# A change to a kernel

A Trainium2 kernel in raw Bass. Each change is traced through the code before it is run; then its result is given, and at the end why.

## The inputs

From the reference program:

~~~python
kernel_name = 'mk_perceiver_d4_seqx_r8_e424c1'
~~~

The reference program's inputs, by name, type and shape:

~~~text
x: float32 [2, 128, 256]
ctx_2048: float32 [2, 2048, 256]
mask_BxS2_ik0: int32 [2, 2048]
mask_Bx1xSxS_fk0: float32 [2, 1, 128, 128]
mask_BxS2_ff1: float32 [2, 2048]
L0_xattn_Wq: float32 [256, 256]
L0_xattn_Wg: float32 [256, 256]
L0_xattn_bg: float32 [256]
L0_xattn_Wkv: float32 [512, 256]
L0_xattn_Wo: float32 [256, 256]
L0_attn_Wq: float32 [256, 256]
L0_attn_bq: float32 [256]
L0_attn_Wk: float32 [256, 256]
L0_attn_bk: float32 [256]
L0_attn_Wv: float32 [256, 256]
L0_attn_bv: float32 [256]
L0_attn_Wo: float32 [256, 256]
L0_attn_bo: float32 [256]
L0_ffn_W1: float32 [1024, 256]
L0_ffn_W2: float32 [256, 1024]
L0_ffn_W3: float32 [1024, 256]
L1_xattn_Wq: float32 [256, 256]
L1_xattn_bq: float32 [256]
L1_xattn_Wk: float32 [256, 256]
L1_xattn_bk: float32 [256]
L1_xattn_Wv: float32 [256, 256]
L1_xattn_bv: float32 [256]
L1_xattn_Wo: float32 [256, 256]
L1_xattn_bo: float32 [256]
L1_xattn_ln_gamma: float32 [256]
L1_xattn_ln_beta: float32 [256]
L1_xattn_residual_scale: float32 []
L1_attn_w_qkv: float32 [256, 6144]
L1_attn_w_o: float32 [2048, 256]
L1_ffn_weight: float32 [256, 256]
L1_ffn_norm_weight: float32 [256]
L2_xattn_Wq: float32 [256, 256]
L2_xattn_Wk: float32 [256, 256]
L2_xattn_Wv: float32 [256, 256]
L2_xattn_Wo: float32 [256, 256]
L2_xattn_gate: float32 [1, 32, 1, 1]
L2_attn_wq_a: float32 [256, 64]
L2_attn_q_a_norm_w: float32 [64]
L2_attn_wq_b: float32 [64, 2048]
L2_attn_wkv_a: float32 [256, 128]
L2_attn_kv_a_norm_w: float32 [64]
L2_attn_wkv_b: float32 [64, 2048]
L2_attn_wo: float32 [1024, 256]
L2_ffn_W_up: float32 [1024, 256]
L2_ffn_b_up: float32 [1024]
L2_ffn_W_down: float32 [128, 1024]
L2_ffn_b_down: float32 [128]
L2_ffn_W_q: float32 [1024, 128]
L2_ffn_keys: float32 [8, 45, 2, 64]
L2_ffn_down_embed: float32 [2048, 128]
L2_ffn_up_embed: float32 [2048, 256]
L3_xattn_Wq: float32 [256, 256]
L3_xattn_bq: float32 [256]
L3_xattn_Wk: float32 [256, 256]
L3_xattn_bk: float32 [256]
L3_xattn_Wv: float32 [256, 256]
L3_xattn_bv: float32 [256]
L3_xattn_Wqf: float32 [64, 16]
L3_xattn_Wkf: float32 [64, 16]
L3_xattn_Wo: float32 [256, 256]
L3_xattn_bo: float32 [256]
L3_attn_Wq: float32 [256, 256]
L3_attn_Wk: float32 [256, 256]
L3_attn_Wv: float32 [256, 256]
L3_attn_Wo: float32 [256, 256]
L3_ffn_gate_w: float32 [256, 64]
L3_ffn_bias: float32 [64]
L3_ffn_w_gate: float32 [64, 256, 96]
L3_ffn_w_up: float32 [64, 256, 96]
L3_ffn_w_down: float32 [64, 96, 256]
L3_ffn_ws_gate: float32 [256, 96]
L3_ffn_ws_up: float32 [256, 96]
L3_ffn_ws_down: float32 [96, 256]
~~~

## The kernel

This version passes the check below. Parts that the changes do not touch are left out, as marked.

~~~python
from contextlib import ExitStack
import numpy as np
import concourse.bass as bass
from concourse import mybir
ALU = mybir.AluOpType
ACT = mybir.ActivationFunctionType
AX = mybir.AxisListType.X
F32 = mybir.dt.float32
BF16 = mybir.dt.bfloat16
I32 = mybir.dt.int32
U32 = mybir.dt.uint32
P = 128
B = 2
D = 256
KC = D // P
T = B * P
S2 = 2048
NT = S2 // P
# ... lines 19 to 93 left out
    def __init__(self, widths):
        self.at, n = {}, 0
        for name, w in widths:
            self.at[name] = (n, w)
            n += w
        self.n = n
# ... lines 100 to 103 left out
    def __init__(self, env, name):
        self.env, self.nc, self.name = env, env.nc, name
        self.stack, self.sems = ExitStack(), []
        self.n = env.layers_begun
        env.layers_begun += 1
    def sb(self, name, shape, dt=F32):
        return self.stack.enter_context(self.nc.sbuf_tensor(f"{self.name}_{name}", shape, dt))
    def bank(self, name):
        return self.stack.enter_context(self.nc.psum_tensor(f"{self.name}_bank_{name}", [P, 512], F32))
    def banks(self, name, n):
        return self.stack.enter_context(self.nc.psum_tensor(f"{self.name}_banks_{name}", [P, n * 512], F32))
    def sem(self, name):
        s = self.nc.alloc_semaphore(f"{self.name}_{name}")
        self.sems.append(s)
        return s
# ... lines 119 to 129 left out
    def close(self):
        self.stack.close()
        self.env.previous_sems = self.sems
class Chain:
    def __init__(self, eng, sem):
        self.eng, self.sem, self.n = eng, sem, 0
# ... lines 136 to 140 left out
    def __init__(self, L, name, n=B):
        self.L, self.n = L, n
        self.sum, self.out = L.sb(f"{name}_plus_eps", [P, n]), L.sb(f"{name}_inv_sqrt", [P, n])
        self.s_sum, self.s_out = L.sem(f"{name}_plus_eps_ready"), L.sem(f"{name}_inv_sqrt_ready")
# ... lines 145 to 152 left out
    def __init__(self, L, bank):
        self.L, self.bank = L, bank
        self.xn = L.sb("xn", [P, B, D])
        self.xT = L.sb("xT", [P, KC, T])
        self.stats = L.sb("ln_stats", [P, B, 6])
        self.mv = L.sb("ln_mv", [P, B, 2])
        self.rstd = InvSqrt(L, "ln_var")
        self.s_norm = L.sem("normed")
        self.s_turn = L.sem("xn_turned")
        self.s_xT = L.sem("xT_ready")
# ... lines 163 to 176 left out
    def tensor(self, pe, idle=0):
        idle_products(self.L, self.bank, idle)
        turn(self.L, pe, self.bank, self.xn, self.s_norm, B, self.s_turn)
# ... lines 180 to 195 left out
class Tail:
    def __init__(self, L, y, bank_t, bank_o, wo, bias=None, ys=B):
        self.L, self.y, self.bank_t, self.bank_o, self.wo, self.bias, self.ys = L, y, bank_t, bank_o, wo, bias, ys
        self.yT = L.sb("yT", [P, KC, T])
        self.s_y = L.sem("y_ready")
        self.s_turn = L.sem("y_turned")
        self.s_yT = L.sem("yT_ready")
        self.s_out = L.sem("out_ready")
    def tensor(self, pe):
        nc = self.L.nc
        turn(self.L, pe, self.bank_t, self.y, self.s_y, self.ys, self.s_turn)
        idle_products(self.L, self.bank_o, 3)
        pe.wait_ge(self.s_yT, 1)
        for b in range(B):
            for k in range(KC):
                i = nc.tensor.matmul(self.bank_o[:, b * D:(b + 1) * D], self.yT[:, k, b * P:(b + 1) * P],
                                     self.wo[:, k * D:(k + 1) * D], start=(k == 0), stop=(k == KC - 1))
        i.then_inc(self.s_out, 1)
    def scalar(self, act):
        act.wait_ge(self.s_turn, 1)
        self.L.nc.scalar.activation(self.yT[:, :, :].rearrange("p k t -> p (k t)"), self.bank_t[:, :],
# ... lines 217 to 227 stand in the diff
        for k in range(KC):
            i = L.nc.tensor.matmul(bank[:, m * cols:(m + 1) * cols], w[:, k, m * P:(m + 1) * P], xT[:, k, :],
                                   start=(k == 0), stop=(k == KC - 1))
    return i
def project(L, bank, w, xT):
# ... lines 233 to 238 left out
class LinearRead:
    VW = P + 1
    def __init__(self, L, banks, qf, y, ys_scale=None):
        self.L, self.banks, self.qf, self.y = L, banks, qf, y
        self.kvd = L.sb("kv_blocks", [P, B, KC, P + 8])
        self.ksum = L.sb("k_sum", [P, B, KC, 1])
        self.z = L.sb("z", [P, B, D // 16])
        self.s_kvd, self.s_att = L.sem("kv_blocks_ready"), L.sem("attended")
    def blocks(self, dve, chain, b):
        nc, const = self.L.nc, self.L.env.const
# ... lines 249 to 254 left out
            i = nc.vector.tensor_scalar(self.kvd[:, b, c, P:P + 8], const("head16"), self.ksum[:, b, c, :], None, ALU.mult)
        i.then_inc(self.s_kvd, 1)
    def tensor(self, pe):
        for b in range(B):
            pe.wait_ge(self.s_kvd, b + 1)
            for c in range(KC):
                i = self.L.nc.tensor.matmul(self.banks[b][:, c * (P + 8):(c + 1) * (P + 8)],
                                            self.qf[:, c, b * P:(b + 1) * P], self.kvd[:, b, c, :], start=True, stop=True)
            i.then_inc(self.s_att, 1)
# ... lines 264 to 274 left out
L0X = Fields([("Wk", KC * D), ("Wq", KC * D), ("Wg", KC * D), ("Wv", KC * D), ("Wo", KC * D), ("bg", D)])
def pack_L0X(i):
    wk, wv = np.split(i["L0_xattn_Wkv"].T, 2, 1)
# ... lines 278 to 280 left out
def layer_L0X(env):
    L = Layer(env, "L0X")
# ... lines 283 to 285 left out
    wk, wv = (w(n).rearrange("p (k n) -> p k n", k=KC) for n in ("Wk", "Wv"))
    VW = LinearRead.VW
    bank_x, bank_q, bank_g = L.bank("xT"), L.bank("q_and_summary1"), L.bank("g_and_summary0")
    bank_k = [L.bank(f"k{j}") for j in range(3)]
    bank_m = [L.bank(f"moments{b}") for b in range(B)]
    bank_s = [bank_g, bank_q]
    head = Head(L, bank_x)
# ... lines 293 to 296 left out
    NB = 3
# ... lines 298 to 303 left out
    read = LinearRead(L, bank_s, qf, y)
    s_chain = L.sem("dve_chain")
    s_q, s_g, s_qmin, s_qexp, s_gt, s_gp, s_qf = (L.sem(n) for n in (
        "q_done", "g_done", "qmin_ready", "qexp_ready", "gate_tanh", "gpre_ready", "q_features"))
    s_k, s_kmin, s_kexp, s_kf, s_ks = (L.sem(n) for n in ("k_done", "kmin_ready", "kexp_ready", "k_features", "k_summed"))
# ... lines 309 to 313 left out
    env.prefetch(L, "L0A")
    block = env.block
    @block.sync
    def _(sp):
        L.begin(sp)
        for j in range(B * 4):
            sp.dma_start(tokens[:, j, :, :].rearrange("p t d -> p (t d)"), env.dram["L0X_tokens"][j]).then_inc(s_tok[j], 16)
# ... lines 321 to 326 stand in the diff
        def keys(i):
            b, t = pairs[i]
            if i == 0:
                pe.wait_ge(env.s_first, 32)
            else:
                env.wait_context(pe, b, 2 * t // 4 * 4)
            if i >= 3:
                pe.wait_ge(s_kf, i - 2)
            for u in range(2):
                for k in range(KC):
                    m = nc.tensor.matmul(bank_k[i % 3][:, u * D:(u + 1) * D], env.ctx(k, b, 2 * t + u), wk[:, k, :],
                                         start=(k == 0), stop=(k == KC - 1))
            m.then_inc(s_k, 1)
# ... lines 340 to 366 left out
        env.wait_weights(pe, "L0X")
        pe.wait_ge(head.s_xT, 1)
        project_T(L, bank_q, wq, head.xT).then_inc(s_q, 1)
        project(L, bank_g, wg, head.xT).then_inc(s_g, 1)
        for i in range(N):
            if i + 2 < N:
                keys(i + 2)
            moments(i)
            if i == NP + 1:
                pe.wait_ge(s_gt, 1)
                summary(0)
# ... lines 378 to 383 stand in the diff
        L.begin(pool)
        pool.wait_ge(env.s_consts, 16)
# ... lines 386 to 388 left out
    def _(act):
# ... lines 390 to 405 left out
        for i in range(1, N):
            exp_k(i)
# ... lines 408 to 413 stand in the diff
        L.begin(dve)
        chain = Chain(dve, s_chain)
        def k_min(i):
            dve.wait_ge(s_k, i + 1)
            if i >= NB:
                dve.wait_ge(s_kexp, i - NB + 1)
            nc.vector.tensor_scalar(kmin[:, i % NB, :], bank_k[i % 3][:, :], 0.0, None, ALU.min).then_inc(s_kmin, 1)
# ... lines 421 to 468 left out
L0A = Fields([("Wq", KC * D), ("Wk", KC * D), ("Wv", KC * D), ("Wo", KC * D), ("bq", KC), ("bk", D), ("bv", D), ("bo", D)])
# ... lines 470 to 472 left out
def layer_L0A(env):
    L = Layer(env, "L0A")
    nc, w = env.nc, env.weights("L0A")
    wq, wk, wv = (w(n).rearrange("p (k n) -> p k n", k=KC) for n in ("Wq", "Wk", "Wv"))
# ... lines 477 to 482 stand in the diff
    qf, kf = L.sb("q_feature", [P, KC, T]), L.sb("k_feature", [P, B, D])
    vo = L.sb("v_ones", [P, B, KC, VW])
    read = LinearRead(L, bank_s, qf, y)
    s_chain, s_q, s_k, s_v, s_kv, s_sum = (L.sem(n) for n in
                                           ("dve_chain", "q_done", "k_done", "v_done", "k_and_v_ready", "summary_done"))
# ... lines 488 to 492 left out
        env.issue_prefetch(sp)
    @block.tensor
# ... lines 495 to 501 stand in the diff
        project_T(L, bank_q, wq, head.xT).then_inc(s_q, 1)
        pe.wait_ge(s_kv, 1)
        for b in range(B):
            for c in range(KC):
# ... lines 506 to 523 stand in the diff
        chain = Chain(dve, s_chain)
        nc.vector.memset(vo[:, :, :, P:VW], 1.0)
        head.vector(dve, chain)
        dve.wait_ge(s_k, 1)
        env.wait_weights(dve, "L0A")
        chain(nc.vector.tensor_tensor(kf[:, :, :], bank_k[:, :].rearrange("p (b n) -> p b n", b=B),
                                      w("bk").unsqueeze(1).to_broadcast([P, B, D]), ALU.add))
        nc.vector.tensor_scalar(kf[:, :, :], kf[:, :, :], 0.0, env.const("decay"), ALU.max, ALU.mult)
        dve.wait_ge(s_v, 1)
# ... lines 533 to 536 left out
        dve.wait_ge(s_q, 1)
# ... lines 538 to 541 left out
        qd = qf[:, :, :].rearrange("p c (b t) -> p (c b) t", b=B)
# ... lines 543 to 551 left out
HC = HID // P
L0F = Fields([("W1", KC * HID), ("W3", KC * HID), ("W2", HC * D)])
def pack_L0F(i):
    return [tiles(i["L0_ffn_W1"].T), tiles(i["L0_ffn_W3"].T), tiles(i["L0_ffn_W2"].T)]
def layer_L0F(env):
# ... lines 557 to 565 stand in the diff
    s_chain, s_w, s_wc, s_fly, s_g, s_u, s_e, s_h, s_o = (L.sem(n) for n in (
        "dve_chain", "w2_rows_done", "w2_copied", "butterfly_step", "gate_done", "up_done", "tanh_ready", "hidden_ready", "out_done"))
    JOBS = HC // 2
    env.prefetch(L, "L1X")
# ... lines 570 to 575 left out
    def _(pe):
        L.begin(pe)
        env.wait_weights(pe, "L0F")
        for j in range(JOBS):
            if j >= 2:
                pe.wait_ge(s_wc, j - 1)
            nc.tensor.matmul(bank_w[j % 2][:, :], env.const("hadamard"), w("W2")[:, j * 512:(j + 1) * 512],
                             start=True, stop=True).then_inc(s_w, 1)
        head.tensor(pe)
        pe.wait_ge(head.s_xT, 1)
        for j in range(JOBS):
            if j >= 2:
                pe.wait_ge(s_h, j - 1)
            for wt, bank, s in ((w1, bank_g, s_g), (w3, bank_u, s_u)):
                for m in range(2):
                    for k in range(KC):
                        at = (2 * j + m) * P
# ... lines 593 to 605 stand in the diff
        head.gpsimd(pool)
        L.clear_previous(pool)
        pool.wait_ge(s_wc, JOBS)
        src, dst = wa, wb
        for n, half in enumerate((1, 2, 4)):
# ... lines 611 to 620 left out
    def _(act):
        L.begin(act)
        for j in range(JOBS):
            act.wait_ge(s_w, j + 1)
            nc.scalar.activation(wa[:, 2 * j:2 * j + 2, :].rearrange("p a d -> p (a d)"), bank_w[j % 2][:, :], ACT.Copy,
                                 scale=0.5 * HID ** -0.5).then_inc(s_wc, 1)
            if j == 1:
                head.scalar(act)
        for j in range(JOBS):
            act.wait_ge(s_g, j + 1)
# ... lines 631 to 636 stand in the diff
        chain = Chain(dve, s_chain)
        head.vector(dve, chain)
        for j in range(JOBS):
# ... lines 640 to 645 left out
        dve.wait_ge(s_o, 1)
        x = env.x[:, :, :].rearrange("p b d -> p (b d)")
        nc.vector.tensor_tensor(x, x, bank_o[:, :], ALU.add).then_inc(env.s_layer, 1)
    L.close()
L1X = Fields([("Wq", KC * D), ("Wk", KC * D), ("Wv", KC * D), ("Wo", KC * D), ("bq", KC), ("bk", KC), ("bv", D),
              ("bo", D), ("gamma", D), ("beta", D), ("rs", 1)])
def pack_L1X(i):
    p = "L1_xattn_"
# ... lines 654 to 659 stand in the diff
    wq, wk, wv = (w(n).rearrange("p (k n) -> p k n", k=KC) for n in ("Wq", "Wk", "Wv"))
    NH, HD, CLIP = 16, 16, 50.0
    VW = HD + 1
    NPAIR = 3
# ... lines 664 to 678 stand in the diff
    oT = L.sb("readT", [P, 4 * P])
    rden = L.sb("inv_den", [P, B, NH])
# ... lines 681 to 701 stand in the diff
        L.begin(sp)
        sp.dma_start(mask_i[:, :], env.dram["L1X_mask"]).then_inc(s_mask, 16)
        env.issue_prefetch(sp)
# ... lines 705 to 729 stand in the diff
                pe.wait_ge(s_cl, 2 * n - 1)
            for c in range(KC):
                for r in range(4):
                    lo, at = 32 * r, (r % 2) * 512 + c * 2 * P
                    rhs = qd[lo:lo + 32, c, b, 2 * r:2 * r + 2, :].rearrange("p h t -> p (h t)")
                    i = nc.tensor.matmul(pair_s[(2 * n + r // 2) % NPAIR][:, at:at + 2 * P],
# ... lines 736 to 738 left out
        def read(u):
            b, t, half = u // per, u % per // 2, u % 2
            pe.wait_ge(s_p, u + 1)
            if half == 0 and t % 2 == 0:
                pe.wait_ge(s_vc, b * NV + t // 2 + 1)
            if b and u == b * per:
                pe.wait_ge(s_oc, b)
            for c in range(KC):
                for j in range(4):
# ... lines 748 to 752 left out
                    if c == KC - 1:
                        i.then_inc(s_o, 1)
        def turn_read(b):
            pe.wait_ge(s_oc, b + 1)
            if b:
                pe.wait_ge(tail.s_y, b)
# ... lines 759 to 799 stand in the diff
                read(2 * n - 2)
        for u in range(HALVES - 3, HALVES):
# ... lines 802 to 804 left out
    @block.gpsimd
    def _(pool):
# ... lines 807 to 832 stand in the diff
            act.wait_ge(s_cl, u + 1)
            if u >= NP:
                act.wait_ge(s_o, 4 * (u - NP + 1))
# ... lines 836 to 842 stand in the diff
        tail.scalar(act)
    @block.vector
# ... lines 845 to 863 stand in the diff
        nc.vector.tensor_scalar(drop[:, :], keep[:, :], -1.0, CLIP, ALU.add, ALU.mult).then_inc(s_keep, 1)
        dve.wait_ge(s_q, 1)
# ... lines 866 to 880 stand in the diff
            chain(nc.vector.tensor_scalar(rden[:, b, :], o[:, :, HD], 1e-8, None, ALU.add))
            chain(nc.vector.reciprocal(rden[:, b, :], rden[:, b, :]))
            nc.vector.tensor_tensor(y[:, b, :].rearrange("p (h e) -> p h e", h=NH), o[:, :, 0:HD],
                                    rden[:, b, :].unsqueeze(2).to_broadcast([P, NH, HD]), ALU.mult).then_inc(tail.s_y, 1)
        for n in range(TILES):
            for half in range(2):
                u = 2 * n + half
                dve.wait_ge(s_s[half], 2 * (n + 1))
                if u >= NP:
                    dve.wait_ge(s_p, u - NP + 1)
# ... lines 891 to 897 stand in the diff
        chain(nc.vector.tensor_scalar(rs[:, :], w("rs"), 0.0, 0.3, ALU.max, ALU.min))
        dve.wait_ge(tail.s_out, 1)
# ... lines 900 to 918 left out
NG = 16 // HG
# ... lines 920 to 926 left out
def layer_L1A(env):
    L = Layer(env, "L1A")
    nc, w = env.nc, env.weights("L1A")
    SCALE = P ** -0.5
    bank_x, bank_o = L.bank("xT"), L.bank("out")
    bank_qk = [L.bank(f"qk{j}") for j in range(2)]
    bank_v, bank_c = L.bank("v"), (L.bank("colsum"), bank_x)
    bank_s = [L.bank(f"scores{j}") for j in range(2)]
    head = Head(L, bank_x)
# ... lines 936 to 942 left out
    s_chain, s_qk, s_qkc, s_v, s_vc, s_s, s_nm, s_e, s_pn, s_c, s_val, s_out = (L.sem(n) for n in (
# ... lines 944 to 949 left out
        at = ((part * HG + h) * KC + k) * P
# ... lines 951 to 1056 left out
        chain = Chain(dve, s_chain)
        head.vector(dve, chain)
        def copy_values(g):
            for j in range(HG // 2):
                dve.wait_ge(s_v, g * (HG // 2) + j + 1)
                nc.vector.tensor_copy(vT[:, g % 2, 2 * j:2 * j + 2, :].rearrange("p h t -> p (h t)"),
                                      bank_v[:, :]).then_inc(s_vc, 1)
# ... lines 1064 to 1100 left out
    L = Layer(env, "L1F")
    nc, w = env.nc, env.weights("L1F")
    QP, QN, EPS_SCALE = 127.0, -128.0, 1e-5
    bank_x, bank_m, bank_w, bank_o = L.bank("xT"), L.bank("max"), L.bank("wsum"), L.bank("out")
    head = Head(L, bank_x)
# ... lines 1106 to 1114 left out
    s_chain, s_wabs, s_wsum, s_ms, s_am, s_mT, s_row, s_top, s_xq, s_turn, s_xqT, s_wq, s_out = (L.sem(n) for n in (
        "dve_chain", "w_abs_ready", "w_sum_done", "mean_square_ready", "abs_max_ready", "max_turned", "row_max_ready", "max_spread",
        "x_quantised", "xq_turned", "xqT_ready", "w_quantised", "out_done"))
# ... lines 1118 to 1156 left out
        chain = Chain(dve, s_chain)
# ... lines 1158 to 1208 left out
    def __init__(self, L, width, bank_s, bank_t, bank_o, mask):
        self.L, self.w, self.HT, self.NH = L, width, P // width, D // width
        self.bank_s, self.bank_t, self.bank_o, self.mask = bank_s, bank_t, bank_o, mask
        self.per = self.NH // self.G
        self.units = B * self.per
        self.qT, self.kT = L.sb("self_qT", [P, KC, T]), L.sb("self_kT", [P, KC, T])
        self.qd = L.sb("self_q_blocks", [P, B, KC, self.HT, P])
        self.vo = L.sb("self_v_ones", [P, B, self.NH, width + 1])
        self.e, self.pT = L.sb("self_exp", [P, 3, self.G, P]), L.sb("self_probsT", [P, 2, self.G * P])
        self.mx, self.inv = L.sb("self_minus_max", [P, 3, self.G]), L.sb("self_inv_den", [P, self.NH])
        self.s_qd, self.s_qd1, self.s_s, self.s_free, self.s_d, self.s_e, self.s_t, self.s_pT, self.s_o = (L.sem(n) for n in (
            "q_blocks_ready", "q_blocks_of_1_ready", "self_scores_done", "self_scores_taken", "self_max_ready", "self_exp_ready",
            "self_turned", "self_probsT_ready", "self_read_step"))
# ... lines 1222 to 1312 left out
    wk = i["L2_xattn_Wk"]
# ... lines 1314 to 1316 left out
def layer_L2X(env):
    L = Layer(env, "L2X")
    nc, w = env.nc, env.weights("L2X")
    wq, wk, wkp, wv = (w(n).rearrange("p (k n) -> p k n", k=KC) for n in ("Wq", "Wk", "Wkp", "Wv"))
    NH, HD, NC, NG = 32, 8, 3, 4
    TRIO = 3 * P
    VW, SCALE = HD + 1, HD ** -0.5
    LOWEST = float(np.finfo(np.float32).min)
    NR = 7
    ring = [L.bank(f"ring{j}") for j in range(NR)]
    bank_o = L.bank("read")
    head = Head(L, ring[2])
# ... lines 1329 to 1333 left out
    kT = L.sb("self_kT", [P, NC, B, P])
# ... lines 1335 to 1376 left out
    before = [NG * sum(sets[:s]) for s in range(NSTG + 1)]
# ... lines 1378 to 1394 left out
    at = {}
    class Turns:
        def __init__(self):
            self.uses = []
# ... lines 1399 to 1694 left out
        chain = Chain(dve, s_chain)
# ... lines 1696 to 1819 left out
    bv = np.asarray(i[p + "bv"]).reshape(2, 2, 4, 16)
    bv = np.concatenate([bv, np.zeros((2, 2, 4, 1), bv.dtype)], 3).transpose(1, 0, 2, 3).reshape(2, 1, 8 * VW3)
    wv = i[p + "Wv"].T.reshape(D, 2, 2, 4, 16).transpose(0, 1, 3, 2, 4).reshape(D, D)
# ... lines 1823 to 1826 left out
NK, RH, TOP, EMB = 45, 8, 8, P + D
# ... lines 1828 to 1831 left out
    keys = np.zeros((P, RH, 2 * NK), np.float32)
# ... lines 1833 to 1839 left out
def layer_L2F(env):
    L = Layer(env, "L2F")
# ... lines 1842 to 1844 left out
    (bank_p0, bank_p1), (bank_x, bank_h) = ([pr[:, j * 512:(j + 1) * 512] for j in range(2)] for pr in pair)
    bank_k = L.bank("keys")
    bank_s = [L.bank(f"sim{j}") for j in range(3)]
    bank_v, bank_kv = bank_s[2], bank_s[0:2]
    bank_e1 = bank_kv[1]
    head = Head(L, bank_x)
    xn, xT = head.xn, head.xT
    NR = 4
# ... lines 1853 to 1855 left out
    JOBS = HC // 4
# ... lines 1857 to 1859 left out
    qT = [beside_gather(r, at, RH * P).rearrange("p (j t) -> p j t", j=RH) for r, at in ((2, 0), (3, 1024))]
# ... lines 1861 to 1885 left out
    M = Layer(env, "L3X")
    env.layers_begun -= 1
    w3 = env.weights("L3X")
    NH, VW, NPAIR = 16, VW3, 8
    wq3, wk3, wv3 = (w3(n).rearrange("p (k n) -> p k n", k=KC) for n in ("Wq", "Wk", "Wv"))
    mask = M.sb("mask", [P, B * NT])
    kT = M.sb("kT", [P, 2, KC, 512])
    NB = 3
    kf, vo = M.sb("k_features", [P, NB, NPAIR, 2, FD]), M.sb("v_ones", [P, NB, NH * VW])
# ... lines 1895 to 1907 left out
     s_zero, s_kvc, s_kvt, s_kvm, s_att, s_y, s_yt, s_yT, s_out, s_x0) = (M.sem(n) for n in names)
# ... lines 1909 to 1951 left out
                i = nc.tensor.matmul(bank[:, n * 2 * NK:(n + 1) * 2 * NK], qT[b][:, j, :], w("keys")[:, j * 2 * NK:(j + 1) * 2 * NK],
                                     start=True, stop=True)
# ... lines 1954 to 1997 left out
        def keys(n, c):
            b, q = divmod(n, 4)
            env.wait_context(pe, b, 4 * q)
            if n == 0 and c == 0:
                pe.wait_ge(s_pre1, 1)
            else:
                pe.wait_ge(s_kc, 2 * n + c)
            for k in range(KC):
                i = nc.tensor.matmul(bank_k[:, :], wk3[:, k, c * P:(c + 1) * P], env.ctx4(k, b, q),
                                     start=(k == 0), stop=(k == KC - 1))
            i.then_inc(s_k, 1)
# ... lines 2009 to 2026 left out
        def values(n):
            b, t = steps[n]
            if n == 0:
                pe.wait_ge(s_simc, 3)
            else:
                pe.wait_ge(s_vc, n)
            for k in range(KC):
                i = nc.tensor.matmul(bank_v[:, 0:D], env.ctx(k, b, t), wv3[:, k, :], start=(k == 0), stop=(k == KC - 1))
            i.then_inc(s_v, 1)
# ... lines 2036 to 2178 left out
        for j, bank in enumerate((bank_k, bank_e1)):
# ... lines 2180 to 2194 left out
        def copy_keys(n, c):
            act.wait_ge(s_k, 2 * n + c + 1)
            if n >= 2:
                act.wait_ge(s_f, 8 * (n - 1))
            nc.scalar.activation(kT[:, n % 2, c, :], bank_k[:, :], ACT.Identity, bias=w3("bk")[:, c:c + 1]).then_inc(s_kc, 1)
# ... lines 2200 to 2271 left out
        chain = Chain(dve, s_chain)
# ... lines 2273 to 2275 left out
        for j, bank in enumerate((bank_p0, bank_p1)):
# ... lines 2277 to 2459 left out
    L = Layer(env, "L2A")
# ... lines 2461 to 2464 left out
    bank_r, bank_k, bank_t, bank_o = L.bank("q_swapped"), L.bank("k"), L.bank("v_and_turn"), L.bank("read")
    head = Head(L, bank_q[0])
# ... lines 2467 to 2472 left out
    qT, kT = L.sb("qT", [P, NH2, T]), L.sb("kT", [P, NH2, T])
# ... lines 2474 to 2484 left out
     s_o, s_oc, s_out) = (L.sem(n) for n in names)
    units = [(g, b) for g in range(NH2 // G) for b in range(B)]
    NU = len(units)
    NJ = NH2 // 2
    AHEAD = 4
    NV = 2 * B
# ... lines 2491 to 2608 left out
        def copy_k(j):
            act.wait_ge(s_k, j + 1)
            for u in range(2):
                nc.scalar.activation(kT[LAT * u:LAT * (u + 1), 2 * j + u, :], bank_k[LAT * u:LAT * (u + 1), 0:T],
                                     ACT.Copy).then_inc(s_kc, 1)
# ... lines 2614 to 2647 left out
        chain = Chain(dve, s_chain)
# ... lines 2649 to 2727 left out
    L = Layer(env, "L3A")
    nc, w = env.nc, env.weights("L3A")
    wq, wk, wv = (w(n).rearrange("p (k n) -> p k n", k=KC) for n in ("Wq", "Wk", "Wv"))
    bank_x, bank_v = L.bank("xT"), L.bank("v")
    bank_s, bank_t, bank_o = ([L.bank(f"{n}{j}") for j in range(2)] for n in ("scores", "turn", "read"))
    head = Head(L, bank_x)
    y = L.sb("y", [P, B, D])
    tail = Tail(L, y, bank_x, bank_v, w("Wo"))
    at = SmallAttention(L, 16, bank_s, bank_t, bank_o, lambda b: env.const("causal"))
    s_chain, s_q, s_k, s_v, s_qc, s_kc, s_vc = (L.sem(n) for n in ("dve_chain", "q_done", "k_done", "v_done", "q_copied", "k_copied",
                                                                   "v_copied"))
# ... lines 2739 to 2775 left out
        chain = Chain(dve, s_chain)
# ... lines 2777 to 2796 left out
NPAIR, SEAT = PER // 2, 64
# ... lines 2798 to 2813 left out
def layer_L3F(env):
    L = Layer(env, "L3F")
# ... lines 2816 to 2818 left out
    bank_x, bank_r, bank_y = L.bank("xT_and_hiddenT"), L.bank("router_and_weightsT"), L.bank("y")
    bank_ga, bank_gu, bank_o = L.bank("gathered"), L.bank("gate_up"), L.bank("expert_out")
    head = Head(L, bank_x)
    NR = 4
# ... lines 2823 to 2828 left out
    NB = 3
# ... lines 2830 to 3105 left out
    L.close()
PACKED = {"L0X": (L0X, pack_L0X), "L0A": (L0A, pack_L0A), "L0F": (L0F, pack_L0F), "L1X": (L1X, pack_L1X),
          "L1A": (L1A, pack_L1A), "L1F": (L1F, pack_L1F), "L2X": (L2X, pack_L2X), "L2A": (L2A, pack_L2A),
          "L2F": (L2F, pack_L2F), "L3X": (L3X, pack_L3X), "L3A": (L3A, pack_L3A), "L3F": (L3F, pack_L3F)}
EXTRA = {"L0X": EXTRA_L0X, "L1X": EXTRA_L1X, "L1A": EXTRA_L1A, "L2X": EXTRA_L2X, "L2F": EXTRA_L2F, "L3X": EXTRA_L3X, "L3F": EXTRA_L3F}
LAYERS = {"L0X": layer_L0X, "L0A": layer_L0A, "L0F": layer_L0F, "L1X": layer_L1X, "L1A": layer_L1A, "L1F": layer_L1F,
# ... lines 3112 to 3117 stand in the diff
        self.x = stack.enter_context(nc.sbuf_tensor("x", [P, B, D], F32))
        self.ctxT = stack.enter_context(nc.sbuf_tensor("ctxT", [P, B, 4, KC, S2 // 4], F32))
        self.consts = stack.enter_context(nc.sbuf_tensor("consts", [P, const_fields.n], F32))
        self.slots = [stack.enter_context(nc.sbuf_tensor(f"slot{j}", [P, SLOT], F32)) for j in range(2)]
        self.s_x, self.s_consts, self.s_first = (stack.enter_context(nc.semaphore(n)) for n in (
            "x_loaded", "consts_loaded", "first_keys_and_context_loaded"))
        self.s_ctx = [stack.enter_context(nc.semaphore(f"context_loaded{j}")) for j in range(B * 4)]
        self.s_w = {n: stack.enter_context(nc.semaphore(f"weights_{n}_loaded")) for n in self.order if n in PACKED}
        self.s_out = stack.enter_context(nc.semaphore("out_stored"))
# ... lines 3127 to 3132 stand in the diff
    def ctx(self, k, b, t):
        q, r = t // 4, t % 4
        return self.ctxT[:, b, q, k, r * P:(r + 1) * P]
    def ctx4(self, k, b, q):
        return self.ctxT[:, b, q, k, :]
    def wait_context(self, eng, b, t):
# ... lines 3139 to 3154 stand in the diff
    def load_context(self, sp, j):
# ... lines 3156 to 3162 stand in the diff
    with ExitStack() as stack:
        env = Env(nc, stack, dram, cf)
        with nc.Block("load") as block:
            @block.sync
            def _(sp):
                half, kw, n = S2 // 8, L0X.at["Wk"][1], L0X.n
                first, slot = dram["ctxT"][0].rearrange("p (k t) -> p k t", k=KC), env.slot("L0X")
                sp.dma_start(slot[:, 0:kw], dram["L0X"][:, 0:kw]).then_inc(env.s_first, 16)
                sp.dma_start(env.ctxT[:, 0, 0, :, 0:half], first[:, :, 0:half]).then_inc(env.s_first, 16)
                sp.dma_start(env.x[:, :, :], dram["x"].rearrange("b p d -> p b d")).then_inc(env.s_x, 16)
                sp.dma_start(env.consts[:, :], dram["consts"]).then_inc(env.s_consts, 16)
                sp.dma_start(env.ctxT[:, 0, 0, :, half:2 * half], first[:, :, half:2 * half]).then_inc(env.s_ctx[0], 16)
                sp.dma_start(slot[:, kw:n], dram["L0X"][:, kw:n]).then_inc(env.s_w["L0X"], 16)
        with nc.Block("layers") as block:
            env.block = block
# ... lines 3178 to 3183 stand in the diff
                sp.dma_start(out.rearrange("b p d -> p b d"), env.x[:, :, :]).then_inc(env.s_out, 16)
                sp.wait_ge(env.s_out, 16)
                for j in range(B * 4):
                    sp.wait_ge(env.s_ctx[j], 16)
def kernel(**inputs):
# ... lines 3189 to 3202 left out
    dram = {k[3:-5]: nc.dram_tensor(k, v.shape, _mybir.dt.from_np(v.dtype), kind="ExternalInput").ap()
# ... lines 3204 to 3208 left out
~~~

## The check

Each version is built for the chip and then run in the instruction-level simulator with its race detector on. The run must end, and the outputs must be finite and agree with the reference within bounds. A version can fail by a data race, a semaphore race, a deadlock, NaN or inf, wrong values, a read of memory that it has not written, or a refusal by the build. The simulator fills memory that was never written with NaN and refuses most reads of bytes that still belong to an earlier tile.

## Change 1, to the kernel above

~~~diff
--- before.py
+++ after.py
@@ -217,11 +217,11 @@
                                     ACT.Copy).then_inc(self.s_yT, 1)
     def vector(self, dve, chain):
         nc, x = self.L.nc, self.L.env.x[:, :, :].rearrange("p b d -> p (b d)")
-        dve.wait_ge(self.s_out, 1)
         if self.bias is not None:
             xb = self.L.env.x
             chain(nc.vector.tensor_tensor(xb[:, :, :], xb[:, :, :],
                                           self.bias.unsqueeze(1).to_broadcast([P, B, D]), ALU.add))
+        dve.wait_ge(self.s_out, 1)
         nc.vector.tensor_tensor(x, x, self.bank_o[:, :], ALU.add).then_inc(self.L.env.s_layer, 1)
 def project_T(L, bank, w, xT, n_out=KC, cols=T):
     for m in range(n_out):
@@ -321,6 +321,7 @@
             if j + 1 < B * 4:
                 env.load_context(sp, j + 1)
         env.issue_prefetch(sp)
+        env.load_weights(sp, "L1X")
     @block.tensor
     def _(pe):
         L.begin(pe)
@@ -378,6 +379,7 @@
         pe.wait_ge(s_qf, 1)
         summary(1)
         read.tensor(pe)
+        env.early.keys(pe, bank_k[1][:, :], 0, 0)
         tail.tensor(pe)
     @block.gpsimd
     def _(pool):
@@ -408,6 +410,7 @@
             if i == NP + 2:
                 copy_moments(0)
         copy_moments(1)
+        env.early.copy_keys(act, bank_k[1][:, :], 0, 0)
         tail.scalar(act)
     @block.vector
     def _(dve):
@@ -477,6 +480,7 @@
     VW = LinearRead.VW
     bank_x, bank_q, bank_k, bank_v = L.bank("xT"), L.bank("q"), L.bank("k"), L.bank("v")
     bank_s = [L.bank(f"summary{b}") for b in range(B)]
+    bank_e = [L.bank(f"early{j}") for j in range(2)]
     head = Head(L, bank_x)
     y = L.sb("y", [P, B, D])
     tail = Tail(L, y, bank_q, bank_k, w("Wo"), bias=w("bo"))
@@ -495,7 +499,8 @@
     def _(pe):
         L.begin(pe)
         env.wait_weights(pe, "L0A")
-        head.tensor(pe, 7)
+        env.early.keys(pe, bank_e[0][:, :], 0, 1)
+        head.tensor(pe, 3)
         pe.wait_ge(head.s_xT, 1)
         project(L, bank_k, wk, head.xT).then_inc(s_k, 1)
         project(L, bank_v, wv, head.xT).then_inc(s_v, 1)
@@ -506,18 +511,25 @@
                 m = nc.tensor.matmul(bank_s[b][:, c * VW:(c + 1) * VW], kf[:, b, c * P:(c + 1) * P], vo[:, b, c, :],
                                      start=True, stop=True)
             m.then_inc(s_sum, 1)
+        env.early.keys(pe, bank_e[1][:, :], 0, 2)
         read.tensor(pe)
         tail.tensor(pe)
+        pe.wait_ge(env.early.s_kc, 3)
+        env.early.keys(pe, bank_e[1][:, :], 0, 3)
     @block.gpsimd
     def _(pool):
         L.begin(pool)
         head.gpsimd(pool)
         L.clear_previous(pool)
+        env.early.set_ones(pool)
     @block.scalar
     def _(act):
         L.begin(act)
+        env.early.copy_keys(act, bank_e[0][:, :], 0, 1)
         head.scalar(act)
+        env.early.copy_keys(act, bank_e[1][:, :], 0, 2)
         tail.scalar(act)
+        env.early.copy_keys(act, bank_e[1][:, :], 0, 3)
     @block.vector
     def _(dve):
         L.begin(dve)
@@ -557,9 +569,10 @@
     L = Layer(env, "L0F")
     nc, w = env.nc, env.weights("L0F")
     w1, w3 = (w(n).rearrange("p (k n) -> p k n", k=KC) for n in ("W1", "W3"))
-    bank_x, bank_o = L.bank("xT"), L.bank("out")
+    bank_w = [L.bank(f"w2_{j}") for j in range(2)]
+    bank_x = L.bank("xT")
     bank_g, bank_u = ([L.bank(f"{n}{j}") for j in range(2)] for n in ("gate", "up"))
-    bank_w = [L.bank(f"w2_{j}") for j in range(2)]
+    bank_o = L.bank("out")
     head = Head(L, bank_x)
     e, r, h = L.sb("tanh", [P, 2, 512]), L.sb("sig", [P, 2, 512]), L.sb("hidden", [P, HC, T])
     wa, wb = L.sb("w2_a", [P, HC, D]), L.sb("w2_b", [P, HC, D])
@@ -593,13 +606,18 @@
                         i = nc.tensor.matmul(bank[j % 2][:, m * T:(m + 1) * T], wt[:, k, at:at + P], head.xT[:, k, :],
                                              start=(k == 0), stop=(k == KC - 1))
                 i.then_inc(s, 1)
+        pe.wait_ge(s_wc, JOBS)
+        env.early.keys(pe, bank_w[0][:, :], 0, 4)
         pe.wait_ge(s_fly, 3)
         pe.wait_ge(s_h, JOBS)
+        pe.wait_ge(env.early.s_kc, 4)
         for b in range(B):
             for m in range(HC):
                 i = nc.tensor.matmul(bank_o[:, b * D:(b + 1) * D], h[:, m, b * P:(b + 1) * P], wb[:, m, :],
                                      start=(m == 0), stop=(m == HC - 1))
         i.then_inc(s_o, 1)
+        env.early.first_values = bank_w[1][:, :]
+        env.early.values(pe, env.early.first_values, 0, 0)
     @block.gpsimd
     def _(pool):
         L.begin(pool)
@@ -631,6 +649,7 @@
             if j >= 2:
                 act.wait_ge(s_h, j - 1)
             nc.scalar.activation(e[:, j % 2, :], bank_g[j % 2][:, :], ACT.Tanh, scale=0.5).then_inc(s_e, 1)
+        env.early.copy_keys(act, bank_w[0][:, :], 0, 4)
     @block.vector
     def _(dve):
         L.begin(dve)
@@ -654,6 +673,9 @@
     return [tiles(i[f"{p}W{n}"].T) for n in "qkvo"] + [per_channel(i[p + "bq"]), per_channel(i[p + "bk"])] + \
         [every_row(i[p + n]) for n in ("bv", "bo", "ln_gamma", "ln_beta", "residual_scale")]
 EXTRA_L1X = {"L1X_mask": lambda i: i["mask_BxS2_ik0"].reshape(B * NT, P).T}
+FRONT_K, FRONT_V = 7, 2
+K_STEPS = (4, 10, 13, 15, 19, 21, 23, 25, 27)
+V_STEPS = (1, 2, 3, 5, 7, 9, 11, 12, 14, 16, 17, 20, 24, 26)
 def layer_L1X(env):
     L = Layer(env, "L1X")
     nc, w = env.nc, env.weights("L1X")
@@ -664,15 +686,14 @@
     pair_s = [L.banks(f"scores{j}", 2) for j in range(NPAIR)]
     bank_p, bank_o = L.bank("proj"), L.bank("read")
     bank_q, bank_v, bank_x = (pair_s[j][:, 0:512] for j in range(NPAIR))
-    front_k, front_v = (bank_p, pair_s[2][:, 512:1024]), (bank_v, pair_s[1][:, 512:1024])
+    early, bank_e = env.early, pair_s[0][:, 512:1024]
+    front_k, front_v = (bank_p, pair_s[2][:, 512:1024]), (early.first_values, bank_v)
     head = Head(L, bank_x)
     y = L.sb("y", [P, B, D])
     tail = Tail(L, y, bank_q, bank_v, w("Wo"))
     qT = L.sb("qT", [P, KC, T])
     qd = L.sb("q_blocks", [P, KC, B, 8, P])
-    kT = L.sb("kT", [P, B, KC, S2])
-    vop = L.sb("v_ones", [P, NT, NH * VW + 32 - VW])
-    vo = vop[:, :, 0:NH * VW].rearrange("p t (h e) -> p t h e", e=VW)
+    kT, vop = early.kT, early.vop
     mask_i, keep, drop = L.sb("mask_int", [P, B * NT], I32), L.sb("keep", [P, B * NT]), L.sb("drop", [P, B * NT])
     NP = 3
     sc, pr = L.sb("clipped", [P, NP, 8 * P]), L.sb("probs", [P, NP, 8 * P])
@@ -681,21 +702,26 @@
     delta, dsq = L.sb("delta", [P, B, D]), L.sb("delta_stats", [P, B, 6])
     dmv, rs = L.sb("delta_mv", [P, B, 2]), L.sb("res_scale", [P, 1])
     dinv = InvSqrt(L, "delta_var")
-    (s_chain, s_mask, s_q, s_qd, s_k, s_kc, s_v, s_vc, s_cl, s_p, s_o, s_keep, s_oc, s_ot) = (L.sem(n) for n in (
-        "dve_chain", "mask_loaded", "q_done", "q_blocks_ready", "k_done", "k_copied", "v_done", "v_copied",
-        "clipped_ready", "probs_ready", "read_step", "mask_ready", "readT_copied", "read_turned"))
+    (s_chain, s_mask, s_q, s_qT, s_cl, s_p, s_o, s_keep, s_oc, s_ot) = (L.sem(n) for n in (
+        "dve_chain", "mask_loaded", "q_done", "qT_ready", "clipped_ready", "probs_ready", "read_step", "mask_ready",
+        "readT_copied", "read_turned"))
+    s_k, s_kc, s_v, s_vc = early.s_k, early.s_kc, early.s_v, early.s_vc
+    s_qd = [L.sem(f"q_blocks_of_{b}_ready") for b in range(B)]
     s_s = [L.sem(f"scores_done_half{half}") for half in range(2)]
     NJ = 4 * KC
     NV = NT // 2
     TILES = B * NT
     HALVES = 2 * TILES
     per = 2 * NT
-    k_step = {n: j for j, n in enumerate((1, 3, 7, 10, 15, 19, 22, 26))}
-    v_step = {n: j for j, n in enumerate((5, 8, 12, 14, 17, 21, 24, 27))}
+    k_step = {n: j for j, n in enumerate(K_STEPS, FRONT_K)}
+    v_step = {n: j for j, n in enumerate(V_STEPS, FRONT_V)}
     TURN = 18
     def placed(steps, n):
         return sum(m < n for m in steps)
     env.prefetch(L, "L1A")
+    def q_blocks(eng, c, b):
+        eng.tensor_tensor(qd[:, c, b, :, :], qT[:, c, b * P:(b + 1) * P].unsqueeze(1).to_broadcast([P, 8, P]),
+                          env.const("head16").unsqueeze(2).to_broadcast([P, 8, P]), ALU.mult).then_inc(s_qd[b], 1)
     block = env.block
     @block.sync
     def _(sp):
@@ -705,25 +731,6 @@
     @block.tensor
     def _(pe):
         L.begin(pe)
-        def project_k(b, j):
-            q, c = j // KC, j % KC
-            env.wait_context(pe, b, 4 * q)
-            if b == 0 and j >= 2:
-                pe.wait_ge(s_kc, j - 1)
-            for k in range(KC):
-                i = nc.tensor.matmul((bank_p if b else front_k[j % 2])[:, :], wk[:, k, c * P:(c + 1) * P], env.ctx4(k, b, q),
-                                     start=(k == 0), stop=(k == KC - 1))
-            i.then_inc(s_k, 1)
-        def project_v(b, j):
-            bank = bank_p if b else front_v[j % 2]
-            env.wait_context(pe, b, 2 * j // 4 * 4)
-            if b == 0 and j >= 2:
-                pe.wait_ge(s_vc, j - 1)
-            for u in range(2):
-                for k in range(KC):
-                    i = nc.tensor.matmul(bank[:, u * D:(u + 1) * D], env.ctx(k, b, 2 * j + u), wv[:, k, :],
-                                         start=(k == 0), stop=(k == KC - 1))
-            i.then_inc(s_v, 1)
         def scores(n):
             b, t = divmod(n, NT)
             if n:
@@ -759,41 +766,33 @@
             for j in range(4):
                 i = nc.tensor.transpose(bank_p[:, j * P:(j + 1) * P], oT[:, j * P:(j + 1) * P], env.const("ident"))
             i.then_inc(s_ot, 1)
-        env.wait_weights(pe, "L1X")
-        project_k(0, 0)
-        project_v(0, 0)
-        project_k(0, 1)
+        early.values(pe, front_v[1], 0, 1)
         head.tensor(pe)
-        project_k(0, 2)
+        early.keys(pe, front_k[0][:, :], 0, 5)
         pe.wait_ge(head.s_xT, 1)
         project_T(L, bank_q, wq, head.xT).then_inc(s_q, 1)
-        project_v(0, 1)
-        for j in range(3, 7):
-            project_k(0, j)
-        for j in range(2, 5):
-            project_v(0, j)
-        project_k(0, 7)
-        for j in range(5, NV):
-            project_v(0, j)
-        pe.wait_ge(s_qd, 1)
-        pe.wait_ge(s_vc, NV)
+        early.keys(pe, front_k[1], 0, 6)
+        pe.wait_ge(s_vc, FRONT_V)
         for n in range(TILES):
-            if n == 0:
-                pe.wait_ge(s_kc, NJ)
-            if n >= NT and n % 4 == 0:
-                pe.wait_ge(s_kc, NJ + KC * ((n - NT) // 4 + 1))
+            b, t = divmod(n, NT)
+            if t == 0:
+                pe.wait_ge(s_qd[b], KC)
+            if n % 4 == 0:
+                pe.wait_ge(s_kc, b * NJ + KC * (t // 4 + 1))
+            if n == 1:
+                pe.wait_ge(s_kc, FRONT_K)
             scores(n)
             if n >= 2:
                 read(2 * n - 3)
             if n in k_step or n in v_step or n == TURN:
-                pe.wait_ge(s_kc, NJ + placed(k_step, n))
-                pe.wait_ge(s_vc, NV + placed(v_step, n))
+                pe.wait_ge(s_kc, FRONT_K + placed(k_step, n))
+                pe.wait_ge(s_vc, FRONT_V + placed(v_step, n))
                 if n > TURN:
                     pe.wait_ge(tail.s_y, 1)
             if n in k_step:
-                project_k(1, k_step[n])
+                early.keys(pe, bank_p[:, :], *divmod(k_step[n], NJ))
             if n in v_step:
-                project_v(1, v_step[n])
+                early.values(pe, bank_p[:, :], *divmod(v_step[n], NV))
             if n == TURN:
                 turn_read(0)
             if n:
@@ -807,26 +806,21 @@
         L.begin(pool)
         head.gpsimd(pool)
         L.clear_previous(pool)
+        pool.wait_ge(s_qT, 1)
+        for c in range(KC):
+            q_blocks(nc.gpsimd, c, 1)
         dinv.gpsimd(pool)
     @block.scalar
     def _(act):
         L.begin(act)
-        def copy_k(b, j):
-            q, c = j // KC, j % KC
-            act.wait_ge(s_k, b * NJ + j + 1)
-            nc.scalar.activation(kT[:, b, c, q * 512:(q + 1) * 512], (bank_p if b else front_k[j % 2])[:, :], ACT.Identity,
-                                 bias=w("bk")[:, c:c + 1]).then_inc(s_kc, 1)
         def copy_read(b):
             act.wait_ge(s_o, 4 * (b + 1) * per)
             if b:
                 act.wait_ge(s_ot, b)
             nc.scalar.activation(oT[:, :], bank_o[:, :], ACT.Copy).then_inc(s_oc, 1)
-        env.wait_weights(act, "L1X")
-        copy_k(0, 0)
-        copy_k(0, 1)
         head.scalar(act)
-        for j in range(2, NJ):
-            copy_k(0, j)
+        for j in (5, 6):
+            early.copy_keys(act, front_k[j - 5][:, :], 0, j)
         act.wait_ge(s_keep, 1)
         for u in range(HALVES):
             n, half = divmod(u, 2)
@@ -836,7 +830,7 @@
             nc.scalar.activation(pr[:, u % NP, :], sc[:, u % NP, :], ACT.Exp, bias=drop[:, n:n + 1],
                                  scale=keep[:, n:n + 1]).then_inc(s_p, 1)
             if half == 0 and n in k_step:
-                copy_k(1, k_step[n])
+                early.copy_keys(act, bank_p[:, :], *divmod(k_step[n], NJ))
             if u == per + 1:
                 copy_read(0)
         copy_read(1)
@@ -845,19 +839,9 @@
     def _(dve):
         L.begin(dve)
         chain = Chain(dve, s_chain)
+        early.copy_values(dve, front_v[0], 0, 0)
         head.vector(dve, chain)
-        nc.vector.memset(vo[:, :, :, HD], 1.0)
-        chain(nc.vector.memset(vop[:, :, NH * VW:], 1.0))
-        env.wait_weights(dve, "L1X")
-        bv = w("bv").rearrange("p (h e) -> p h e", h=NH).unsqueeze(1).to_broadcast([P, 2, NH, HD])
-        def add_v(b, j):
-            dve.wait_ge(s_v, b * NV + j + 1)
-            if b:
-                dve.wait_ge(s_o, 4 * (4 * j + 4))
-            nc.vector.tensor_tensor(vo[:, 2 * j:2 * j + 2, :, 0:HD],
-                                    (bank_p if b else front_v[j % 2])[:, :].rearrange("p (t h e) -> p t h e", t=2, h=NH), bv,
-                                    ALU.add).then_inc(s_vc, 1)
-        add_v(0, 0)
+        early.copy_values(dve, front_v[1], 0, 1)
         dve.wait_ge(s_mask, 16)
         chain(nc.vector.tensor_copy(drop[:, :], mask_i[:, :]))
         chain(nc.vector.tensor_scalar(keep[:, :], drop[:, :], 0.5, None, ALU.is_gt))
@@ -866,15 +850,15 @@
         for c in range(KC):
             i = nc.vector.tensor_scalar(qT[:, c, :], bank_q[:, c * T:(c + 1) * T], w("bq")[:, c:c + 1], HD ** -0.5,
                                         ALU.add, ALU.mult)
-        chain(i)
-        add_v(0, 1)
+        i.then_inc(s_qT, 1)
+        dve.wait_ge(s_qT, 1)
         for c in range(KC):
-            for b in range(B):
-                i = nc.vector.tensor_tensor(qd[:, c, b, :, :], qT[:, c, b * P:(b + 1) * P].unsqueeze(1).to_broadcast([P, 8, P]),
-                                            env.const("head16").unsqueeze(2).to_broadcast([P, 8, P]), ALU.mult)
-        i.then_inc(s_qd, 1)
-        for j in range(2, NV):
-            add_v(0, j)
+            q_blocks(nc.vector, c, 0)
+        def add_v(j):
+            b, j = divmod(j, NV)
+            if b:
+                dve.wait_ge(s_o, 4 * (4 * j + 4))
+            early.copy_values(dve, bank_p[:, :], b, j)
         def divide(b):
             dve.wait_ge(s_ot, b + 1)
             o = bank_p[:, :].rearrange("p (h e) -> p h e", e=32)
@@ -891,7 +875,7 @@
                 nc.vector.tensor_scalar(sc[:, u % NP, :], pair_s[u % NPAIR][:, :], CLIP, -CLIP, ALU.min,
                                         ALU.max).then_inc(s_cl, 1)
             if n in v_step:
-                add_v(1, v_step[n])
+                add_v(v_step[n])
             if n == TURN:
                 divide(0)
         divide(1)
@@ -3112,6 +3096,55 @@
           "L2X": layer_L2X, "L2A": layer_L2A, "L2F": layer_L2F, "L3A": layer_L3A, "L3F": layer_L3F}
 ORDER = ["L0X", "L0A", "L0F", "L1X", "L1A", "L1F", "L2X", "L2A", "L2F", "L3X", "L3A", "L3F"]
 SLOT = 30 * 256
+BEHIND = {"L1X": L0A}
+class EarlyKeys:
+    def __init__(self, env, stack):
+        self.env, self.nc = env, env.nc
+        self.kept = ExitStack()
+        self.kT = self.kept.enter_context(env.nc.sbuf_tensor("L1X_kT", [P, B, KC, S2], F32))
+        self.s_k, self.s_kc, self.s_v, self.s_vc, self.s_ones = (stack.enter_context(env.nc.semaphore(f"L1X_{n}")) for n in (
+            "keys_done", "keys_copied", "values_done", "values_copied", "values_ones_set"))
+    def open_values(self):
+        self.vop = self.kept.enter_context(self.env.nc.sbuf_tensor("L1X_v_ones", [P, NT, 16 * 17 + 32 - 17], F32))
+    def vo(self):
+        return self.vop[:, :, 0:16 * 17].rearrange("p t (h e) -> p t h e", e=17)
+    def close(self):
+        self.kept.close()
+    def weight(self, name):
+        return self.env.weights("L1X")(name).rearrange("p (k n) -> p k n", k=KC)
+    def set_ones(self, pool):
+        self.nc.gpsimd.memset(self.vo()[:, :, :, 16], 1.0).then_inc(self.s_ones, 1)
+        self.nc.gpsimd.memset(self.vop[:, :, 16 * 17:], 1.0).then_inc(self.s_ones, 1)
+    def keys(self, pe, bank, b, j):
+        q, c = j // KC, j % KC
+        wk = self.weight("Wk")
+        self.env.wait_weights(pe, "L1X")
+        self.env.wait_context(pe, b, 4 * q)
+        for k in range(KC):
+            i = self.nc.tensor.matmul(bank, wk[:, k, c * P:(c + 1) * P], self.env.ctx4(k, b, q), start=(k == 0), stop=(k == KC - 1))
+        i.then_inc(self.s_k, 1)
+    def copy_keys(self, act, bank, b, j):
+        q, c = j // KC, j % KC
+        self.env.wait_weights(act, "L1X")
+        act.wait_ge(self.s_k, b * 4 * KC + j + 1)
+        self.nc.scalar.activation(self.kT[:, b, c, q * 512:(q + 1) * 512], bank, ACT.Identity,
+                                  bias=self.env.weights("L1X")("bk")[:, c:c + 1]).then_inc(self.s_kc, 1)
+    def values(self, pe, bank, b, j, us=(0, 1)):
+        wv = self.weight("Wv")
+        self.env.wait_weights(pe, "L1X")
+        self.env.wait_context(pe, b, 2 * j // 4 * 4)
+        for u in us:
+            for k in range(KC):
+                i = self.nc.tensor.matmul(bank[:, u * D:(u + 1) * D], self.env.ctx(k, b, 2 * j + u), wv[:, k, :],
+                                          start=(k == 0), stop=(k == KC - 1))
+        if us[-1] == 1:
+            i.then_inc(self.s_v, 1)
+    def copy_values(self, dve, bank, b, j):
+        bv = self.env.weights("L1X")("bv").rearrange("p (h e) -> p h e", h=16).unsqueeze(1).to_broadcast([P, 2, 16, 16])
+        self.env.wait_weights(dve, "L1X")
+        dve.wait_ge(self.s_v, b * NT // 2 + j + 1)
+        self.nc.vector.tensor_tensor(self.vo()[:, 2 * j:2 * j + 2, :, 0:16],
+                                     bank.rearrange("p (t h e) -> p t h e", t=2, h=16), bv, ALU.add).then_inc(self.s_vc, 1)
 class Env:
     def __init__(self, nc, stack, dram, const_fields):
         self.nc, self.stack, self.dram, self.cf = nc, stack, dram, const_fields
@@ -3127,6 +3160,7 @@
         self.s_layer, self.s_cleared, self.s_begun = (stack.enter_context(nc.semaphore(n)) for n in (
             "layer_done", "layer_semaphores_cleared", "layer_begun"))
         self.next, self.layers_begun, self.previous_sems, self.block = None, 0, [], None
+        self.early = EarlyKeys(self, stack)
     order = ORDER
     def const(self, name):
         return self.cf.view(self.consts, name)
@@ -3139,16 +3173,17 @@
         if t % 4 == 0:
             eng.wait_ge(self.s_ctx[b * 4 + t // 4], 16)
     def slot(self, name):
-        return self.slots[self.order.index(name) % 2]
+        at = BEHIND[name].n if name in BEHIND else 0
+        return self.slots[self.order.index(name) % 2][:, at:at + PACKED[name][0].n]
     def weights(self, name):
         f = PACKED[name][0]
         return lambda field: f.view(self.slot(name), field)
     def wait_weights(self, eng, name):
         eng.wait_ge(self.s_w[name], 16)
     def load_weights(self, sp, name):
-        n = PACKED[name][0].n
-        assert n <= SLOT, (name, n)
-        sp.dma_start(self.slot(name)[:, 0:n], self.dram[name]).then_inc(self.s_w[name], 16)
+        n, at = PACKED[name][0].n, BEHIND[name].n if name in BEHIND else 0
+        assert at + n <= SLOT, (name, n)
+        sp.dma_start(self.slot(name), self.dram[name]).then_inc(self.s_w[name], 16)
     def prefetch(self, L, name):
         i = self.order.index(L.name) + 1
         self.next = self.order[i] if i < len(self.order) else None
@@ -3156,7 +3191,7 @@
         sp.dma_start(self.ctxT[:, j // 4, j % 4, :, :],
                      self.dram["ctxT"][j].rearrange("p (k t) -> p k t", k=KC)).then_inc(self.s_ctx[j], 16)
     def issue_prefetch(self, sp):
-        if self.next in PACKED:
+        if self.next in PACKED and self.next not in BEHIND:
             self.load_weights(sp, self.next)
 def build(nc, dram, out):
     cf = Fields([(n, a.shape[1]) for n, a in constants().items()])
@@ -3178,6 +3213,10 @@
             for name in env.order:
                 if name in LAYERS:
                     LAYERS[name](env)
+                if name == "L0X":
+                    env.early.open_values()
+                if name == "L1X":
+                    env.early.close()
             @block.sync
             def _(sp):
                 sp.wait_ge(env.s_layer, env.layers_begun)
~~~

### Trace

1. Hunks in order.
- `Tail.vector`: the `s_out` wait moves below the bias add on `env.x`.
- L0X sync: loads the L1X weights (`s_w["L1X"]`).
- L0X PE/ACT: `early.keys` and `copy_keys` (0,0) through `bank_k[1]`; `s_k`, `s_kc`, `early.kT`.
- L0A: two banks `bank_e`; keys 1, 2, 3 and their copies; `set_ones` on Pool (`vop`, `s_ones`).
- L0F: bank order changed; key 4 into `bank_w[0]`, values (0,0) into `bank_w[1]`; new waits `s_wc`, `early.s_kc`.
- L1X: `FRONT_K=7`, `FRONT_V=2`, new step tuples; `kT`, `vop`, `s_k`, `s_kc`, `s_v`, `s_vc` come from `early`; `s_qd` per batch; `s_qT`; `q_blocks` on DVE and Pool; the `vo`/`vop` memsets leave DVE.
- `EarlyKeys`, `BEHIND`, `slot`, `load_weights`, `issue_prefetch`, `open_values`/`close` in `build`.

2. Weight slot. L0A.n = 4·512 + 2 + 3·256 = 2818. L1X.n = 2048 + 2 + 2 + 4·256 + 1 = 3077. Sum 5895 ≤ `SLOT` 7680, so the assert holds. Both sit in slot 1 (indices 1 and 3), in disjoint columns. Slot 1 is next loaded for L1F (index 5), after L1X.

3. SBUF. `early.kT` is 2·2·2048·4 = 32 KiB per partition, now live from the start; `vop` is 16·287·4 = 18,368 bytes from L0A on. The environment holds x 2 KiB, ctxT 32 KiB, slots 60 KiB, kT 32 KiB: 126 KiB plus consts. The L0X tiles (`tokens` among them) are left out, so the total cannot be formed. Release order: kT, layer tiles opened and closed, vop, later layers, then `early.close()` after `L.close()` of L1X: last in, first out.

4. `Tail.vector`. Does the bias add hit x while someone reads it? In L0A the DVE reaches the tail after its `s_k` wait, and `s_k` follows `pe.wait_ge(head.s_xT, 1)`, which follows the normalisation that reads x. `chain(...)` sits between the bias add and the final add.

5. `bank_k[1]` in L0X. PE writes it after `pe.wait_ge(s_qf, 1)`, `summary(1)`, `read.tensor(pe)`; the latter waits `s_kvd` ≥ 2, raised by DVE. `k_min` reads the bank on DVE. The bodies of `exp_k` and `moments` are left out. ACT's `copy_keys` waits `s_k` ≥ 1 and precedes `tail.scalar`, hence `s_yT`, `s_out`, `s_layer`.

6. L0A banks: 4 + 2 + 2 = 8. `bank_e[1]` takes key 2, then key 3 behind `pe.wait_ge(env.early.s_kc, 3)` (copies 0, 1, 2). Key 3 and its copy fall after the tail, in bank 7 by allocation order. In L0F bank 7 is `bank_o` (2 + 1 + 4 + 1), and its matmuls wait `env.early.s_kc` ≥ 4. That closes it. No deadlock: copy 2 needs key 2, which follows `s_kv` from DVE and `head.s_xT` from ACT, and ACT's `head.scalar` stands ahead of copy 2.

7. L0F. Key 4 into `bank_w[0]` follows `pe.wait_ge(s_wc, JOBS)`, which also frees `bank_w[1]` for values (0,0). Copy 4 reads bank 0; in L1X bank 0 is `bank_q`, written by `project_T` after `head.s_xT`, raised by ACT's `head.scalar` behind copy 4 on the ACT queue, which the Trainium skill, "PSUM — Partial Sum Buffer", calls strict FIFO. `first_values` names `bank_w[1]`, bank 1, which is `pair_s[0][:, 512:1024]` in L1X. DVE reads it under the old name first thing in L1X, under `s_v` ≥ 1; `pe.wait_ge(s_vc, FRONT_V)` precedes `scores(0)`. The handle is used after L0F's `L.close()`; the builder's treatment of that is not printed. In the printed L1X lines nothing writes `pair_s[0]`'s second bank before that read.

8. L1X counts. Keys total 16 = 7 + 9 `K_STEPS`; values 16 = 2 + 14 `V_STEPS`. The tuples are disjoint and omit `TURN` 18.
- n=0 needs `s_kc` ≥ 2, n=4 needs 4, n=8 needs 6: covered by the front. n=12 needs 8: step 4 gives key 7. 
- n=16 needs 10: steps 10, 13 give 8, 9. n=20 needs 12: steps 15, 19. n=24 needs 14: 21, 23. n=28 needs 16: 25, 27.
- `read(u)` needs `s_vc` ≥ b·8 + t//2 + 1. Values 2..7 come at n = 1, 2, 3, 5, 7, 9; value j is needed at n = 2j+1, always later. Values 8..15 come at 11, 12, 14, 16, 17, 20, 24, 26, needed at 17, 19, ..., 31.
- `add_v` for b=1 waits `s_o` ≥ 16j+16, that is reads up to u = 4j+3, issued at n = 2j+3. j=0 placed at 11, j=5 at 20 needs n=13, j=7 at 26 needs n=17. All precede.
- `bank_p` reuse: step n=1 waits `s_kc` ≥ 7, covering copy 5 out of `bank_p`; later steps wait the placed counts. `divide(0)` sits after n=17's `add_v`, and n > 18 waits `tail.s_y`.
- `front_k[1]` is in `pair_s[2]`, first scored at n=1 ((2·1+0)%3 = 2), behind the n==1 wait. `bank_x` likewise.

9. `s_qd`. DVE raises `s_qd[0]` twice, Pool `s_qd[1]` twice; PE waits KC = 2 at n=0 and n=16. Pool reads `qT`, `head16` in SBUF only, after `s_qT`. Legal, and ordered.

10. Removed block: the DVE memsets of the ones in `vop`, with their `chain`. Before, they preceded `add_v` on DVE, so `s_vc` ordered them before PE's `read`. Now `set_ones` writes `vo()[:, :, :, 16]` and `vop[:, :, 272:]` on Pool in L0A and raises `s_ones` twice. The diff defines `s_ones` and increments it; no `wait_ge` on it appears anywhere, and unchanged code cannot name it. Is there a transitive order? The memsets come after `L.clear_previous(pool)` in L0A, so any signal from that call precedes them. A later Pool signal would be needed: in L0F `head.gpsimd`, `clear_previous` and the butterfly's `s_fly`, on which PE waits `s_fly` ≥ 3. The Trainium skill, "GPSIMD Engine Reference", states that each Q7 core serves its own 16 partitions of every instruction in turn and that an instruction completes only when all eight cores are done. A butterfly instruction over 128 partitions completes after every core has finished its share of the earlier memsets, so `s_fly` covers them. PE's `read` in L1X comes after that wait on the PE queue. The DVE writes of columns 0:16 are other bytes.

11. Write-after-read at the memsets. `vop` is allocated once L0X's tiles are released, so it takes their addresses, directly above kT. The memsets follow `L.begin(pool)` and `head.gpsimd(pool)`, which depends on the statistics of x taken after L0X's final add. L0X's ACT copy 0 and PE work all precede that add by step 5. Closed, subject to the unprinted `L.begin`.

12. Semaphores of `early` live on the outer stack and are outside `L.sems`, so `clear_previous` leaves them; their counts are cumulative from single engines. The dropped `env.wait_weights` calls for L1X are repeated inside `keys`, `values` (on `pe`) and both copies (on `act` and `dve`).

13. Weighing. No printed line leads to a certain fault. Counts, bank aliases and the slot layout all close. The riskiest new accesses are PE's read of the Pool-written ones, closed only indirectly by `pe.wait_ge(s_fly, 3)` while `s_ones` is unused, and DVE's read of L0F's released `bank_w[1]`, closed by `s_v` and `pe.wait_ge(s_vc, FRONT_V)`. Residual risks are a race report on the ones, a refused stale-bank read, and SBUF space in L0X with 32 KiB more. The forecast is a pass, narrowly.

Verdict before the run: it passes the check (chance of passing: 54 in 100).

### Result

The version passed the check. It also gave the right result on a Trainium2 chip.

## Why change 1 passed

A near version read memory that it had not written, or went out of bounds:

~~~text
RuntimeError: Attempt to read data for psum tensor L1X_banks_scores0 (id: 25) accessed memory that's potentially conflicting with
  - L0F_bank_w2_1 (line 112, 
~~~

From that version to this one:

~~~diff
--- before.py
+++ after.py
@@ -617,5 +617,6 @@
                                      start=(m == 0), stop=(m == HC - 1))
         i.then_inc(s_o, 1)
-        env.early.values(pe, bank_w[1][:, :], 0, 0)
+        env.early.first_values = bank_w[1][:, :]
+        env.early.values(pe, env.early.first_values, 0, 0)
     @block.gpsimd
     def _(pool):
@@ -687,5 +688,5 @@
     bank_q, bank_v, bank_x = (pair_s[j][:, 0:512] for j in range(NPAIR))
     early, bank_e = env.early, pair_s[0][:, 512:1024]
-    front_k, front_v = (bank_p, pair_s[2][:, 512:1024]), (bank_e, bank_v)
+    front_k, front_v = (bank_p, pair_s[2][:, 512:1024]), (early.first_values, bank_v)
     head = Head(L, bank_x)
     y = L.sb("y", [P, B, D])
~~~

The most fragile place is the hand-over of the first value pair from L0F to L1X through PSUM. PE writes it with `env.early.values(pe, env.early.first_values, 0, 0)` into `bank_w[1]`. L0F then closes, and L1X allocates `pair_s[0]` over the same bank.

The deciding rule is the simulator's, shown in the message: most reads through a newer tile, this one among them, are refused while the bytes still belong to an earlier one. The near version set `front_v` to `(bank_e, bank_v)`, with `bank_e = pair_s[0][:, 512:1024]`. Its `early.copy_values(dve, front_v[0], 0, 0)` therefore read `L1X_banks_scores0`, which nothing had written under that name, and the message names the owner, `L0F_bank_w2_1`. That copy is the only user of `front_v[0]` and the only access that differs between the two versions, so it is the refused instruction. This version reads through `early.first_values`, the handle that wrote the bytes.

Three waits in the code give the order:
- `pe.wait_ge(s_wc, JOBS)` frees the bank before the write.
- `dve.wait_ge(self.s_v, b * NT // 2 + j + 1)`, value 1, holds the read.
- `pe.wait_ge(s_vc, FRONT_V)`, value 2, holds `scores(0)` off the bank.

Both versions address the same bank behind the same waits, so the near failure is likely a naming matter only; no run of the near version on a chip is shown. This version was right on a chip.

The trace in hindsight. Step 7 decided it: it placed `bank_w[1]` under `pair_s[0]`, as the message confirms, and saw the read go through the old name. Step 13 still listed that read as a refusal risk, whereas the old name is what avoids the refusal.

The result settles three doubts: the released handle is accepted, SBUF fits, and no race was reported on the ones despite the unwaited `s_ones`.

Steps resting on left-out lines include 5 (`exp_k`, `moments`), 7 (`head.scalar` raising `s_xT`), 10 (Pool raising `s_fly` over 128 partitions) and 11 (`L.begin`, and a guess at `vop`'s address).

To carry over. When a change leaves a result in a PSUM bank for the next layer to pick up, check that the read uses the handle that wrote it, not the new layer's tensor over the same bank. Check also that a wait on that copy precedes the new tensor's first write there.
